# A change to a kernel

A Trainium2 kernel in raw Bass. Each change is traced through the code before it is run; then its result is given, and at the end why.

## The inputs

The reference program's inputs, by name, type and shape:

~~~text
L0_attn_x: float32 [8, 512, 128]
L0_attn_ln1_g: float32 [128]
L0_attn_ln1_b: float32 [128]
L0_attn_Wq: float32 [128, 1024]
L0_attn_Wk: float32 [128, 1024]
L0_attn_Wv: float32 [128, 1024]
L0_attn_Wo: float32 [1024, 128]
L0_attn_ln2_g: float32 [128]
L0_attn_ln2_b: float32 [128]
L0_attn_Wf1: float32 [128, 512]
L0_attn_Wf2: float32 [512, 128]
L0_ffn_gate_w: float32 [128, 8]
L0_ffn_gate_b: float32 [8]
L0_ffn_w1: float32 [8, 128, 512]
L0_ffn_b1: float32 [8, 512]
L0_ffn_w2: float32 [8, 512, 128]
L0_ffn_b2: float32 [8, 128]
~~~

## The kernel

This version passes the check below. Parts that the changes do not touch are left out, as marked.

~~~python
from contextlib import ExitStack
import concourse.bass as bass
from concourse import mybir
F32 = mybir.dt.float32
F32R = mybir.dt.float32r
BF16 = mybir.dt.bfloat16
U32 = mybir.dt.uint32
I32 = mybir.dt.int32
ALU = mybir.AluOpType
ACT = mybir.ActivationFunctionType
AX = mybir.AxisListType
P = 128
B, T, D = 8, 512, 128
CH = T // P
H, DH = 16, 64
PAIRS = H // 2
DV1 = DH + 1
# ... lines 18 to 20 left out
TOKENS = B * T
EPS_LN = 1e-5
EPS_DEN = 1e-6
WIDE = 2 * P
REGION = TOKENS + WIDE
# ... lines 26 to 29 left out
YRING = 6
EARLY = 17
DUMMY = TILES - PAIR_ROWS // WIDE
# ... lines 33 to 36 left out
TWO_ROWS = 2 * T * (B - 2)
# ... lines 38 to 40 left out
BY_PE = list(range(2, 10))
READ = 8
def build(nc, x_d, ln1_g, ln1_b, wq_d, wk_d, wv_d, wo_d, ln2_g, ln2_b, wf1_d, wf2_d,
          gate_w, gate_b, w1_d, b1_d, w2_d, b2_d, out_d):
# ... lines 45 to 47 left out
    with ExitStack() as ctx:
        def sb(name, shape, dt=F32):
            return ctx.enter_context(nc.sbuf_tensor(name, shape, dt))
        def sem(name):
            return ctx.enter_context(nc.semaphore(name))
        wq = [sb(f"wq_{k}", [P, H * DH], F32R) for k in ("hi", "lo")]
        wk = [sb(f"wk_{k}", [P, H * DH], F32R) for k in ("hi", "lo")]
        wv = [sb(f"wv_{k}", [P, H * DH], F32R) for k in ("hi", "lo")]
        wo = [sb(f"wo_{k}", [P, PAIRS * D], F32R) for k in ("hi", "lo")]
# ... lines 57 to 64 left out
        periodic = sb("periodic", [P, P + DH])
        ident, exchange = periodic[:, 0:P], periodic[:, DH:DH + P]
        causal = sb("causal", [P, 2, P])
        before = sb("before", [P, P], BF16)
        ones_b = sb("ones_b", [P, P], BF16)
        cols = sb("cols", [P, 4])
        neg_half = sb("neg_half", [P, CH])
        iota_e = sb("iota_e", [P, E])
        gw = sb("gw", [P, E])
        gb = sb("gb", [P, E])
        v_aug = sb("v_aug", [P, CH * H * DV1])
        va = v_aug[:, :].rearrange("p (c h j) -> p c h j", c=CH, h=H)
        w_in = [w2[:, n * 1024:(n + 1) * 1024] for n in range(4)]
        PARTS = [(0, 0, P), (1, 0, P), (2, 0, 512), (0, P, 1024), (1, P, 1024), (2, 512, 1024)]
        hT = [[sb(f"hT{n}_{k}", [P, T], F32R) for k in ("hi", "lo")] for n in range(2)]
        h2T = [sb(f"h2T_{k}", [P, T], F32R) for k in ("hi", "lo")]
        gT = [sb(f"gT_{k}", [P, NF, T], F32R) for k in ("hi", "lo")]
        oT = [sb(f"oT_{k}", [P, T], F32R) for k in ("hi", "lo")]
        state = sb("state", [P, CH - 1, DV1])
        routed = sb("routed", [P, CH, 2, ROW])
        work = sb("work", [P, WORK * T])
# ... lines 86 to 94 left out
        qT = [take(T) for _ in range(2)]
        kT = [take(T) for _ in range(2)]
        ktok = chunks(take(T))
        am_all = take(2 * T).rearrange("p (x s) -> p x s", s=P)
        am = [am_all[:, h * CH:(h + 1) * CH, :] for h in range(2)]
        on = chunks(take(T))
        e_q, e_k = take(T), take(T)
        xln = chunks(take(T))
        xres = chunks(take(T))
        h32 = take(T)
        g32 = [take(T)]
        behind = spot[0]
        g32 = g32 + [take(T)]
        x1_flat = take(T)
        x1 = chunks(x1_flat)
        xx1 = chunks(take(T))
        colT = take(T)
        h232 = take(T)
# ... lines 113 to 116 left out
        xg = [take(2 * ROW, 8 * T if n == 0 else None) for n in range(RING // 2)]
# ... lines 118 to 124 left out
        assert SETTLED + RING == TILES and spot[0] <= 11 * T
        le2 = take(REST * 2 * E, 12 * T).rearrange("p (t e) -> p t e", e=2 * E)
        assert spot[0] <= 13 * T
# ... lines 128 to 130 left out
        assert spot[0] <= 8 * T
        x3_all = take(B * T, ring_end)
        xc = x3_all.rearrange("p (b c d) -> p b c d", b=B, c=CH)
        assert spot[0] <= WORK * T
        z = [v_aug[:, n * 2 * T:(n + 1) * 2 * T] for n in range(4)]
# ... lines 136 to 170 left out
        m32 = sb("m32", [P, MS])
        tidx = sb("tidx", [P, TILES])
        en = sb("en", [P, TILES])
        cx = sb("cx", [P, TILES])
        second = sb("second", [P, TILES])
        tile_e = sb("tile_e", [P, TILES], I32)
        tile_r = sb("tile_r", [P, TILES], I32)
        padi = sb("padi", [P, E], U32)
        pcol = sb("pcol", [P, 1])
        padf = sb("padf", [P, 2 * E, 2])
        u_stats = sb("u_stats", [P, len(UNITS), CH, 6])
        u_mv = sb("u_mv", [P, len(UNITS), CH, 2])
        u_ve = sb("u_ve", [P, len(UNITS), CH])
        u_rs = sb("u_rs", [P, len(UNITS), CH])
        u_nmr = sb("u_nmr", [P, len(UNITS), CH])
        def ps(name, n):
            return ctx.enter_context(nc.psum_tensor(name, [P, n * 512], F32))
        bkA, bkB, bkC = (ps(n, 1)[:, :] for n in ("bank_q", "bank_k", "bank_u"))
        sc_banks = ps("banks_sc", 2)[:, :]
        o_banks = ps("banks_o", 2)[:, :]
        bkY = ps("bank_y", 1)[:, :]
        bkE, bkF = sc_banks[:, 0:512], sc_banks[:, 512:1024]
        bkG, bkH = o_banks[:, 0:512], o_banks[:, 512:1024]
        bank = [bkA, bkB, bkC, bkE, bkF, bkG, bkH, bkY]
        ld_stage = [sem(f"ld_stage{n}") for n in range(2)]
        ld_wq, ld_wk, ld_wv, ld_wo, ld_cols, ld_gate, ld_w2_b1, ld_b2 = (
            sem(n) for n in ("ld_wq", "ld_wk", "ld_wv", "ld_wo", "ld_cols", "ld_gate", "ld_w2_b1", "ld_b2"))
        wof_hi, wof_lo = sem("wof_hi"), sem("wof_lo")
        ld_xln, ld_xres = sem("ld_xln"), sem("ld_xres")
        cst, cst_dve, whi, wlo, w1hi, w1lo = (sem(n) for n in ("cst", "cst_dve", "whi", "wlo", "w1hi", "w1lo"))
        q_mm, k_mm, v_mm, sc_mm, kt_mm, u_mm, o_mm, ot_mm, wo_mm = (
            sem(n) for n in ("q_mm", "k_mm", "v_mm", "sc_mm", "kt_mm", "u_mm", "o_mm", "ot_mm", "wo_mm"))
        q_relu, q_exp, k_relu, k_exp, v_sb, kt_sb, ot_hi, yT_sb = (
            sem(n) for n in ("q_relu", "q_exp", "k_relu", "k_exp", "v_sb", "kt_sb", "ot_hi", "yT_sb"))
        q_phi, k_phi, a_msk, s_part, s_sb, o_den, o_sb, ot_lo = (
            sem(n) for n in ("q_phi", "k_phi", "a_msk", "s_part", "s_sb", "o_den", "o_sb", "ot_lo"))
        ln_st, ln_mv, ln_ve, ln_r, ln_x = ([sem(f"{a}{n}") for n in range(3)]
                                           for a in ("ln_st", "ln_mv", "ln_ve", "ln_r", "ln_x"))
        f1_mm, yt_mm, h2_mm, ff1_mm, ff2_mm, y2_mm, x3_mm, gate_mm, rank_mm = (
            sem(n) for n in ("f1_mm", "yt_mm", "h2_mm", "ff1_mm", "ff2_mm", "y2_mm", "x3_mm", "gate_mm", "rank_mm"))
        h32_sb, h_hi, h_lo, x1_sb, xx_sb, h232_sb, h2_hi, h2_lo, gelu_sb, g_hi, g_lo = (
            sem(n) for n in ("h32_sb", "h_hi", "h_lo", "x1_sb", "xx_sb", "h232_sb", "h2_hi", "h2_lo", "gelu_sb",
                             "g_hi", "g_lo"))
        y2_sb, s3_sb, x3T_sb, lg_sb, lg_st, ex_sb, tp, rk, cnt_sb, rt_sb, dup_sb, x3_st, sct = (
            sem(n) for n in ("y2_sb", "s3_sb", "x3T_sb", "lg_sb", "lg_st", "ex_sb", "tp", "rk", "cnt_sb", "rt_sb", "dup_sb",
                             "x3_st", "sct"))
        plan, nh_set, pads_dmy, dmy_st, pad_st = (sem(n) for n in ("plan", "nh_set", "pads_dmy", "dmy_st", "pad_st"))
        ld_xg = [sem(f"ld_xg{n}") for n in range(RING)]
        res_st = [sem(f"res_st{n}") for n in range(RING)]
        xt_mm, l1_mm, l2_mm, xt_hi, xt_lo, w1_now_hi, w1_now_lo, ht_a, ht_v, yb_sb, yw_sb = (
            sem(n) for n in ("xt_mm", "l1_mm", "l2_mm", "xt_hi", "xt_lo", "w1_now_hi", "w1_now_lo", "ht_a", "ht_v", "yb_sb", "yw_sb"))
        ld_x3 = sem("ld_x3")
        ld_z = [sem(f"ld_z{u}") for u in range(len(UNITS))]
        z_sum, c_sb, c_mm, c_st, c_mv, c_ve, c_r, c_nm, c_out = (
            sem(n) for n in ("z_sum", "c_sb", "c_mm", "c_st", "c_mv", "c_ve", "c_r", "c_nm", "c_out"))
        out_st = sem("out_st")
        LOW, HIGH = slice(0, DH), slice(DH, P)
# ... lines 228 to 232 left out
        PLAN_CLASSES = PLAN_EARLY + 5
        PLAN_PADS = PLAN_CLASSES + 2
        PLAN_DONE = PLAN_PADS + 16
        HALF = NF // 2
        TP_STEPS = 4
        RK_STEPS = 5
        def applied(u):
            return sum(UNITS[v][2] for v in TURN[:TURN.index(u) + 1])
        def unit_rows(u):
            ub, c, n = UNITS[u]
            return xc[:, ub, c:c + n, :]
        def unit_pairs(u, k):
            ub, c, n = UNITS[u]
            return z[ub][:, c:c + n, k, :]
        def unit_bank(u):
            bk = (bkB, bkY, bkF, bkC, bkE, bkA, bkH, bkG)[BY_PE.index(u)]
            n = UNITS[u][2]
            return bk[:, 0:n * P].rearrange("p (c d) -> p c d", c=n)
        def apart(eng):
            eng.wait_ge(nh_set, 1)
        block = ctx.enter_context(nc.Block())
        @block.sync
        def _(sp):
# ... lines 256 to 266 stand in the diff
            def sequence(b):
                if b > 0:
                    sp.wait_ge(xx_sb, b)
                    load_x(xres, b, ld_xres)
                if b + 2 < B:
                    load_xln(b + 2)
                if b + 2 < E:
                    sp.wait_ge(w1lo, b + 1)
                    sp.dma_start(stage[:, b % 2, :], w1_d[b + 2]).then_inc(ld_stage[b % 2], 16)
                if b > 0:
                    store_x3(b - 1)
            def store_x3(b):
                sp.wait_ge(ln_x[2], b + 1)
                sp.dma_start(by_chunk(x3_d[b * T:(b + 1) * T, :]), routed[:, :, 0, 0:D]).then_inc(x3_st, 16)
            load_xln(1)
            load_x(xres, 0, ld_xres)
            sp.wait_ge(wof_lo, 3)
            for e in range(2):
                sp.dma_start(stage[:, e, :], w1_d[e]).then_inc(ld_stage[e], 16)
            sp.wait_ge(wlo, len(PARTS))
            sp.dma_start(w2[:, :].rearrange("p (e t n) -> p e t n", e=E, t=NF),
                         w2_d.rearrange("e (t p) n -> p e t n", p=P)).then_inc(ld_w2_b1, 16)
            sp.dma_start(b1_cols[:, :].rearrange("p (e f) -> p e f", e=E),
                         b1_d.rearrange("e (f p) -> p e f", p=P), allow_slow_non_contiguous=True).then_inc(ld_w2_b1, 16)
            for b in range(B):
                sequence(b)
            def load_tile(t):
                n = t % RING
                at = sp.value_load(tile_r[0:1, t:t + 1], min_val=0, max_val=E * REGION + (DUMMY - 1) * WIDE)
                if t >= RING:
                    sp.wait_ge(res_st[n], 32 * (t // RING))
                sp.dma_start(xg[n], rows_d[bass.ds(at, WIDE), :].rearrange("(p k) w -> p k w", k=2)
                             ).then_inc(ld_xg[n], 16)
            sp.wait_ge(w1lo, E)
            sp.dma_start(b2_rows, b2_d.rearrange("e f -> (e f)").partition_broadcast(P)).then_inc(ld_b2, 16)
            sp.wait_ge(plan, PLAN_ROWS)
            sp.wait_ge(sct, 16 * 2 * CH * (B - 2))
            sp.wait_ge(k_phi, PAIRS * B)
# ... lines 305 to 308 left out
            sp.wait_ge(plan, PLAN_PADS)
            for e in range(E):
                at = sp.value_load(padi[0:1, e:e + 1], min_val=0, max_val=E * REGION - WIDE)
                sp.dma_start(rows_d[bass.ds(at, WIDE), :].rearrange("(p k) w -> p k w", k=2),
                             pads[:, e, :, :]).then_inc(pad_st, 16)
            load_tile(EARLY - 1)
            sp.wait_ge(plan, PLAN_DONE)
            sp.wait_ge(sct, 16 * 2 * CH * B)
            sp.wait_ge(pad_st, 16 * E)
            sp.wait_ge(dmy_st, 16)
            for t in range(EARLY, TILES):
                load_tile(t)
            def load_unit(u):
                b, c, n = UNITS[u]
                at = 2 * (b * T + c * P)
                sp.dma_start(z[b][:, c:c + n, :, :], res_d[at:at + 2 * n * P, :].rearrange(
                    "(c p k) d -> p c k d", p=P, k=2)).then_inc(ld_z[u], 16)
            def store_unit(u):
                b, c, n = UNITS[u]
                sp.wait_ge(c_out, applied(u))
                sp.dma_start(out_d[b, c * P:(c + n) * P, :].rearrange("(c p) d -> p c d", p=P),
# ... lines 330 to 332 left out
            for n in range(RING):
                sp.wait_ge(res_st[n], 32 * len(range(n, TILES, RING)))
            for u in range(B - 2, len(UNITS)):
                load_unit(u)
            for u in TURN:
                store_unit(u)
            sp.wait_ge(out_st, 16 * len(UNITS))
        @block.tensor
        def _(pe):
            def split3(out, w, wcols, m, mcols, first=True, last=True):
                pe.matmul(out, w[0][:, wcols], m[0][:, mcols], start=first, stop=False)
                pe.matmul(out, w[1][:, wcols], m[0][:, mcols], start=False, stop=False)
                return pe.matmul(out, w[0][:, wcols], m[1][:, mcols], start=False, stop=last)
            def blk(c, n=P):
                return slice(c * n, (c + 1) * n)
            ALLT = slice(0, T)
            def turn(out, src):
                for c in range(CH):
                    mm = pe.transpose(out[:, blk(c)], src(c), ident[:, :])
                return mm
            def q_proj(par, p):
                split3(bkA[:, :], wq, blk(p), hT[par], ALLT).then_inc(q_mm, 1)
            def k_proj(par, p):
                split3(bkB[:, :], wk, blk(p), hT[par], ALLT).then_inc(k_mm, 1)
            def v_proj(par, half, c, bk=bkE):
                h, out = hT[par], bk[:, :]
                pe.matmul(out, h[0][:, blk(c)], wv[0][:, blk(half, 512)], start=True, stop=False)
# ... lines 360 to 367 stand in the diff
                        mm = pe.matmul(bkB[:, blk(c)], xln[:, c, :], exchange, start=True, stop=True)
                mm.then_inc(f1_mm, 1)
            def otr(g):
                pe.wait_ge(o_sb, g + 1)
                turn(bkF, lambda c: on[:, c, :]).then_inc(ot_mm, 1)
            def wo_acc(g):
                p = g % PAIRS
                pe.wait_ge(ot_lo, g + 1)
                if p == 0 and g > 0:
                    pe.wait_ge(yT_sb, g // PAIRS)
                split3(bkY[:, :], wo, blk(p), oT, ALLT, first=(p == 0), last=(p == PAIRS - 1)).then_inc(wo_mm, 1)
            def y_t(b, out):
                pe.wait_ge(yT_sb, b + 1)
                turn(out, lambda c: colT[:, blk(c)]).then_inc(yt_mm, 1)
            def h2_t(b, out):
                pe.wait_ge(ln_x[1], b + 1)
                turn(out, lambda c: x1[:, c, :]).then_inc(h2_mm, 1)
            def ffn1(b, f, out):
                if f == 0:
                    pe.wait_ge(h2_lo, b + 1)
                split3(out[:, :], wf1, blk(f), h2T, ALLT).then_inc(ff1_mm, 1)
            def ffn2(b, out):
                for f in range(NF):
                    pe.wait_ge(g_lo, b * NF + f + 1)
# ... lines 392 to 394 left out
            def y2_t(b, out):
                pe.wait_ge(y2_sb, b + 1)
                turn(out, lambda c: colT[:, blk(c)]).then_inc(y2_mm, 1)
            def x3_t(b, out):
                pe.wait_ge(ln_x[2], b + 1)
                turn(out, lambda c: routed[:, c, 0, 0:D]).then_inc(x3_mm, 1)
            def gate(b, out):
                pe.wait_ge(x3T_sb, b + 1)
                for c in range(CH):
                    mm = pe.matmul(out[:, blk(c, E)], colT[:, blk(c)], gw[:, :], start=True, stop=True)
# ... lines 405 to 416 left out
            HEADS = [slice(h * DH, (h + 1) * DH) for h in range(2)]
            def columns(g):
                b, p = g // PAIRS, g % PAIRS
                pe.wait_ge(kt_sb, g + 1)
                pe.wait_ge(v_sb, 2 * CH * b + (CH if p < PAIRS // 2 else 2 * CH))
                for c in range(CH - 1):
                    for h, hs in enumerate(HEADS):
                        mm = pe.matmul(bkC[hs, blk(c, DV1)], ktok[:, c, hs],
# ... lines 425 to 427 left out
                for c in range(CH):
                    for h in range(2):
                        for rows in HEADS:
                            pe.matmul((bkG, bkH)[h][rows, blk(c, DV1)], am[h][:, c, rows],
                                      va[:, c, 2 * p + h, :], start=(c == 0), stop=False)
            def across(g):
                cur = g % 2
                pe.wait_ge(s_sb, g + 1)
                for c in range(1, CH):
                    if c == 2 and g + 1 < B * PAIRS:
                        pe.wait_ge(v_sb, min(CH + g + 1, 2 * CH * B))
                    for n, rows in enumerate(HEADS):
                        for h, hs in enumerate(HEADS):
                            mm = pe.matmul((bkG, bkH)[h][rows, blk(c, DV1)], qT[cur][hs, blk(2 * c + n, DH)],
                                           state[hs, c - 1, :], start=False, stop=(c == CH - 1))
                mm.then_inc(o_mm, 1)
            def scores(g):
                def part(c, n, queries):
                    at = slice(c * P + queries.start, c * P + queries.stop)
                    for h, hs in enumerate(HEADS):
                        mm = pe.matmul((bkE, bkF)[h][HEADS[n], at], kT[g % 2][hs, blk(2 * c + n, DH)],
                                       qT[g % 2][hs, at], start=True, stop=True)
                    return mm
                for c in range(0, CH, 2):
                    part(c, 0, slice(0, P))
                    part(c + 1, 1, slice(0, P))
# ... lines 454 to 456 left out
            def keys_t(g):
                for c in range(CH - 1):
                    mm = pe.transpose(bkC[:, blk(c)], kT[g % 2][:, blk(c)], ident[:, :])
                mm.then_inc(kt_mm, 1)
            def a_free(g):
                pe.wait_ge(q_phi, min(g + 2, B * PAIRS))
            def b_free(g):
                pe.wait_ge(k_phi, min(g + 2, B * PAIRS))
            def step(b, p):
                g = b * PAIRS + p
                first, last = b == 0, b == B - 1
                nxt = g + 1 < B * PAIRS
                npar, np_ = (g + 1) // PAIRS % 2, (g + 1) % PAIRS
                if g > 0:
                    columns(g - 1)
                    if p == 2 and not first:
                        a_free(g - 1)
                        y_t(b - 1, bkA)
                    if p == 3 and not last:
                        b_free(g - 1)
                        front_t(b + 1)
                    across(g - 1)
                if g == 0:
                    pe.wait_ge(k_phi, 1)
                if g > 1:
                    pe.wait_ge(ot_lo, g - 1)
# ... lines 483 to 488 stand in the diff
                    if p == 3:
                        h2_t(b - 1, bkC)
                    if p == 5:
                        y2_t(b - 1, bkB)
                    if p == 6:
                        x3_t(b - 1, bkB)
                if p == 1 and g > 1:
                    wo_acc(g - 2)
                if nxt:
                    a_read = {2: [(x1_sb, b)], 5: [(y2_sb, b)], 7: [(lg_sb, b)]}.get(p, [])
                    if p == 0 and b > 1:
                        a_read = [(cnt_sb, b)]
                    for what, count in a_read:
# ... lines 502 to 508 stand in the diff
                if nxt:
                    if p == 3 and not last:
                        pe.wait_ge(h32_sb, b + 2)
                    b_read = {5: [(s3_sb, b)], 6: [(x3T_sb, b)]}.get(p, [])
# ... lines 513 to 518 stand in the diff
                if g > 1 and p not in (1, 5, 6):
                    wo_acc(g - 2)
                if p == 3:
                    if not first:
                        pe.wait_ge(h232_sb, b)
                    keys_t(g)
                pe.wait_ge(a_msk, g + 1)
                if g == 0:
                    pe.wait_ge(wlo, 6)
                if p < CH:
                    v_proj(b % 2, 1, p)
                elif not last:
                    pe.wait_ge(h_lo, b + 2)
                    v_proj(1 - b % 2, 0, p - CH)
                if g > 0:
                    otr(g - 1)
                if not first:
                    if p == 3:
                        a_free(g)
                        ffn1(b - 1, 0, bkA)
                        b_free(g)
                        ffn1(b - 1, 1, bkB)
                        pe.wait_ge(v_sb, CH + g + 1)
                        ffn1(b - 1, 2, bkE)
                        pe.wait_ge(ot_lo, g)
                        ffn1(b - 1, 3, bkF)
                    if p == 4:
                        a_free(g)
                        ffn2(b - 1, bkA)
                    if p == 6:
                        a_free(g)
                        gate(b - 1, bkA)
                    if p == 7 and not last:
                        a_free(g)
                        ranks(b - 1, bkA)
            pe.wait_ge(cst, 3)
            front_t(0)
            pe.wait_ge(cst, CST_ALL)
            pe.wait_ge(h_lo, 1)
            pe.wait_ge(wlo, 1)
            q_proj(0, 0)
# ... lines 560 to 568 stand in the diff
            X, L, Y, R, S = bank[0], bank[2:4], bank[5:7], bank[1], bank[7]
            def expert(t):
                return pe.value_load(tile_e[0:1, t:t + 1], min_val=0, max_val=E - 1)
            def rows_t(t):
                n = t % RING
                if t >= 1:
                    pe.wait_ge(xt_lo, t)
                pe.wait_ge(ld_xg[n], 16 * (t // RING + 1))
                for k in range(2):
                    mm = pe.transpose(X[:, blk(k)], xg[n][:, k, 0:D], ident[:, :])
                mm.then_inc(xt_mm, 1)
            def layer1(t):
                pe.wait_ge(w1_now_hi, t + 1)
                pe.wait_ge(w1_now_lo, t + 1)
                pe.wait_ge(xt_lo, t + 1)
                a = xT[t % 2]
                for f in range(NF):
                    if t >= 1 and f % HALF == 0:
                        pe.wait_ge((ht_a, ht_v)[f // HALF], t)
                    out = L[f // 2][:, blk(f % 2, WIDE)]
                    split3(out, w1_now[t % 2], blk(f), a, slice(0, WIDE)).then_inc(l1_mm, 1)
            def layer2(t):
                if t >= 2:
                    pe.wait_ge(yb_sb, t - 1)
# ... lines 593 to 603 left out
            def unit_sum(u):
                pe.wait_ge(ld_z[u], 16)
                out = unit_bank(u)
                pe.matmul(out, ident[:, :], unit_pairs(u, 0), start=True, stop=False)
                pe.matmul(out, ident[:, :], unit_pairs(u, 1), start=False, stop=False)
                pe.matmul(out, ident[:, :], unit_rows(u), start=False, stop=True).then_inc(c_mm, 1)
            b = B - 1
            def ffn1_three():
                for f, bk in enumerate((bkF, R, S)):
                    ffn1(b, f, bk)
            def ffn1_last():
                pe.wait_ge(gelu_sb, b * NF + 1)
                ffn1(b, NF - 1, bkF)
# ... lines 617 to 623 left out
            g_last = B * PAIRS - 1
# ... lines 625 to 687 left out
        def _(act):
            def copy(out, src):
                return act.activation(out, src, ACT.Copy)
            def y_copy(b):
                act.wait_ge(wo_mm, PAIRS * (b + 1))
                to, at = (a.rearrange("p (c m j) -> p c m j", m=2, j=P) for a in (colT, bkY[:, :]))
                copy(to[:, :, 0, :], at[:, :, 0, :])
                copy(to[:, :, 1, 0:DH], at[:, :, 1, DH:P])
                copy(to[:, :, 1, DH:P], at[:, :, 1, 0:DH]).then_inc(yT_sb, 1)
            def front_scale(b, reuse):
# ... lines 698 to 700 left out
                act.activation(h32, bkB[:, :], ACT.Identity, bias=cols[:, 1:2], scale=cols[:, 0:1]).then_inc(h32_sb, 1)
# ... lines 702 to 704 left out
            def scale2(b, src):
                act.wait_ge(h2_mm, b + 1)
                act.activation(h232, src[:, :], ACT.Identity, bias=cols[:, 3:4], scale=cols[:, 2:3]).then_inc(h232_sb, 1)
# ... lines 708 to 714 left out
            def exp_table():
                act.activation(probe[:, 1:2], probe[:, 0:1], ACT.Exp)
            def y2_copy(b, src):
                act.wait_ge(ff2_mm, b + 1)
                copy(colT, src[:, :]).then_inc(y2_sb, 1)
            def x3_copy(b, src):
                act.wait_ge(x3_mm, b + 1)
                copy(colT, src[:, :]).then_inc(x3T_sb, 1)
# ... lines 723 to 725 left out
            def ot_high(g):
                act.wait_ge(ot_mm, g + 1)
                copy(oT[0][:, :], bkF[:, :]).then_inc(ot_hi, 1)
            def ktok_copy(g):
                act.wait_ge(kt_mm, g + 1)
                copy(ktok[:, 0:CH - 1, :], bkC[:, 0:(CH - 1) * P].rearrange("p (c d) -> p c d", c=CH - 1)
# ... lines 732 to 745 left out
            def v_copy(n, half, c, bk=bkE):
                act.wait_ge(v_mm, n)
                copy(va[:, c, half * 8:(half + 1) * 8, 0:DH],
                     bk[:, :].rearrange("p (h j) -> p h j", h=8)).then_inc(v_sb, 1)
            def step(b, p):
                g = b * PAIRS + p
                first, last = b == 0, b == B - 1
                nxt = g + 1 < B * PAIRS
                if not first:
                    if p == 4:
                        gelus(b - 1, range(NF), (bkA, bkB, bkE, bkF))
                        exp_table()
# ... lines 758 to 770 left out
                if p == 3 and not first:
                    scale2(b - 1, bkC)
                if nxt:
                    q_exps(g + 1)
                if p == 3 and not first:
                    h2_copy(b - 1)
                if nxt:
                    k_exps(g + 1)
                if p < CH:
                    v_copy(g + CH + 1, 1, p)
                elif not last:
                    v_copy(g + CH + 1, 0, p - CH)
                if g > 0:
                    ot_high(g - 1)
                if p == 2:
                    w1_high(b)
                if p == 3:
                    ktok_copy(g)
                if last and p >= CH:
                    act.wait_ge(plan, PLAN_ROWS)
                    for t in (2 * (p - CH), 2 * (p - CH) + 1):
                        e[t] = expert(t)
            e = {}
            def expert(t):
# ... lines 795 to 807 stand in the diff
            act.wait_ge(ld_wq, 16)
            part_high(0)
            act.wait_ge(ld_wk, 16)
            part_high(1)
            act.wait_ge(ld_wv, 16)
            part_high(2)
# ... lines 814 to 827 stand in the diff
                    step(b, p)
            X, L, R, S = bank[0], bank[2:4], bank[1], bank[7]
            b = B - 1
            def rows_hi(t):
                if t >= 2:
                    act.wait_ge(l1_mm, NF * (t - 1))
                act.wait_ge(xt_mm, t + 1)
                copy(xT[t % 2][0][:, :], X[:, 0:WIDE]).then_inc(xt_hi, 1)
            def hidden_relu(t):
                act.wait_ge(l1_mm, NF * t + HALF)
                for f in range(HALF):
                    ins = act.activation(hTe[t % 2][:, f, :], L[0][:, f * WIDE:(f + 1) * WIDE], ACT.Relu,
                                         bias=b1_cols[:, bass.ds(e[t] * NF + f, 1)])
                ins.then_inc(ht_a, 1)
            def w1_stage(t):
                if t >= 2:
                    act.wait_ge(l1_mm, NF * (t - 1))
                copy(w1_now[t % 2][1][:, :], w1[1][:, bass.ds(e[t] * F, F)]).then_inc(w1_now_lo, 1)
                if READ <= t + 1 < TILES and t + 1 != EARLY:
                    e[t + 1] = expert(t + 1)
            def weigh(t):
                n = t % RING
                act.wait_ge(yb_sb, t + 1)
                if t >= YRING:
                    act.wait_ge(res_st[(t - YRING) % RING], 32 * ((t - YRING) // RING + 1))
                for k in range(2):
                    ins = act.activation(yw[t % YRING][:, k, :], yb[t % 2][:, k, :], ACT.Copy, scale=xg[n][:, k, D + 1:D + 2])
                ins.then_inc(yw_sb, 1)
# ... lines 856 to 858 left out
            def apply(u):
                rows = unit_rows(u)
                src = unit_bank(u) if u in BY_PE else rows
                act.wait_ge(c_nm, TURN.index(u) + 1)
                for c in range(UNITS[u][2]):
                    act.activation(rows[:, c, :], src[:, c, :], ACT.Identity, bias=u_nmr[:, u, c:c + 1],
                                   scale=u_rs[:, u, c:c + 1]).then_inc(c_out, 1)
            def load_x3(i):
                act.dma_start(xc[:, i, :, :], x3_d[i * T:(i + 1) * T, :].rearrange("(c p) d -> p c d", p=P)
# ... lines 868 to 872 left out
            ot_high(B * PAIRS - 1)
# ... lines 874 to 890 left out
            gelus(b, (0, 1), (bkF, R))
            weigh(2)
            gelus(b, (2,), (bkF, R, S))
            rows_hi(5)
            hidden_relu(4)
            gelus(b, (NF - 1,), (bkF,) * NF)
# ... lines 897 to 930 left out
                    hidden_relu(t + 1)
                weigh(t)
                if t == EARLY + 1:
                    act.wait_ge(x3_st, 16 * B)
                    act.wait_ge(pad_st, 16 * E)
                if t in late:
                    late[t]()
            for u in TURN:
                apply(u)
        @block.vector
        def _(dve):
            e = {}
            def expert(t):
                return dve.value_load(tile_e[0:1, t:t + 1], min_val=0, max_val=E - 1)
            def f32(ap):
                return ap.bitcast(F32)
            def low(out, whole, high):
                return dve.tensor_tensor(out, whole, f32(high), ALU.subtract)
            def ln_stats(k, src, i):
                for c in range(CH):
                    ins = dve.bn_stats(stats[k][:, c, :], src[:, c, :])
                ins.then_inc(ln_st[k], 1)
                apart(dve)
                dve.wait_ge(ln_st[k], i + 1)
# ... lines 955 to 973 stand in the diff
                low(hT[par][1][:, :], h32, hT[par][0][:, :]).then_inc(h_lo, 1)
            def residual1(b, src):
                dve.wait_ge(yt_mm, b + 1)
                dve.wait_ge(ld_xres, 16 * (b + 1))
                dve.tensor_tensor(x1, bank_chunks(src), xres, ALU.add).then_inc(x1_sb, 1)
            def stats1(b):
                dve.wait_ge(x1_sb, b + 1)
                ln_stats(1, x1, b)
            def norm2(b):
                dve.wait_ge(xx_sb, b + 1)
                ln_apply(1, lambda c: x1[:, c, :], x1, b)
            def low2(b):
                dve.wait_ge(h2_hi, b + 1)
                dve.wait_ge(h232_sb, b + 1)
                low(h2T[1][:, :], h232, h2T[0][:, :]).then_inc(h2_lo, 1)
            def g_high(b, fs):
                for f in fs:
                    dve.wait_ge(gelu_sb, b * NF + f + 1)
                    dve.tensor_copy(gT[0][:, f, :], g32[f]).then_inc(g_hi, 1)
            def residual2(b, src):
                dve.wait_ge(y2_mm, b + 1)
                dve.tensor_tensor(xx1, bank_chunks(src), xx1, ALU.add).then_inc(s3_sb, 1)
            def stats2(b):
                dve.wait_ge(s3_sb, b + 1)
                ln_stats(2, xx1, b)
            def norm3(b):
                ln_apply(2, lambda c: routed[:, c, 0, 0:D], xx1, b)
            def logits(b, src):
                dve.wait_ge(gate_mm, b + 1)
                dve.tensor_tensor(lg[:, :, :], src[:, 0:CH * E].rearrange("p (c e) -> p c e", c=CH),
                                  gb[:, :].unsqueeze(1).broadcast_to([P, CH, E]), ALU.add
# ... lines 1005 to 1010 left out
            def top2(b):
                apart(dve)
                dve.wait_ge(ex_sb, b + 1)
                for c in range(CH):
                    ins = dve.max(top[:, c, :], pe_[:, c, :])
                ins.then_inc(tp, 1)
                apart(dve)
                dve.wait_ge(tp, TP_STEPS * b + 1)
                for c in range(CH):
                    ins = dve.max_index(topi[:, c, :], top[:, c, :], pe_[:, c, :])
# ... lines 1021 to 1023 left out
                for k in range(2):
                    ins = dve.tensor_tensor(onehot[:, k, :, :],
                                            topi[:, :, k:k + 1].broadcast_to([P, CH, E]),
                                            iota_e[:, :].unsqueeze(1).broadcast_to([P, CH, E]), ALU.is_equal)
                ins.then_inc(tp, 1)
# ... lines 1029 to 1032 left out
            def place(b, src):
                dve.wait_ge(rank_mm, b + 1)
                dve.tensor_tensor(rank[:, :, :], src[:, 0:CH * E].rearrange("p (c e) -> p c e", c=CH),
# ... lines 1036 to 1038 left out
                dve.tensor_tensor(base[:, :], src[:, CH * E:(CH + 1) * E], base[:, :], ALU.add).then_inc(cnt_sb, 1)
# ... lines 1040 to 1042 left out
                dve.tensor_scalar(dest[:, :, :], dest[:, :, :], float(2 * T), None, ALU.add).then_inc(rk, 1)
# ... lines 1044 to 1055 left out
            def ot_low(g):
                dve.wait_ge(ot_hi, g + 1)
                low(oT[1][:, :], bkF[:, :], oT[0][:, :]).then_inc(ot_lo, 1)
# ... lines 1059 to 1064 left out
            def normalise(g):
# ... lines 1066 to 1069 left out
                dve.tensor_scalar(den4, o4[:, :, :, DH], EPS_DEN, None, ALU.max).then_inc(o_den, 1)
# ... lines 1071 to 1073 left out
                dve.tensor_tensor(on.rearrange("p c (h j) -> p h c j", h=2), o4[:, :, :, 0:DH],
                                  rden[:, :].rearrange("p (h c) -> p h c", h=2).unsqueeze(3).broadcast_to(
                                      [P, 2, CH, DH]), ALU.mult).then_inc(o_sb, 1)
            def states(g):
                dve.wait_ge(u_mm, g + 1)
                for c in range(CH - 1):
                    u = bkC[:, c * DV1:(c + 1) * DV1]
                    if c == 0:
                        ins = dve.tensor_copy(state[:, 0, :], u)
                    else:
                        ins = dve.tensor_tensor(state[:, c, :], u, state[:, c - 1, :], ALU.add)
                    if c < CH - 2:
                        ins.then_inc(s_part, 1)
                        dve.wait_ge(s_part, 2 * g + c + 1)
                ins.then_inc(s_sb, 1)
# ... lines 1089 to 1091 left out
            def step(b, p):
                g = b * PAIRS + p
                first, last = b == 0, b == B - 1
                nxt = g + 1 < B * PAIRS
# ... lines 1096 to 1160 left out
            def then(ins):
                planned[0] += 1
                ins.then_inc(plan, 1)
# ... lines 1164 to 1174 left out
            def rows_of(lt, at, n):
                then(dve.tensor_reduce(cx[:, 0:n], lt, AX.X, ALU.add))
                then(dve.tensor_tensor(cx[:, 0:n], tidx[:, 0:n], cx[:, 0:n], ALU.subtract))
                if at > 0:
# ... lines 1179 to 1183 left out
                then(dve.scalar_tensor_tensor(out=tile_r[:, at:at + n], in0=en[:, 0:n], scalar=float(REGION),
                                              in1=cx[:, 0:n], op0=ALU.mult, op1=ALU.add))
                then(dve.tensor_scalar(tile_e[:, at:at + n], en[:, 0:n], float(E - 1), None, ALU.min))
# ... lines 1187 to 1219 left out
                then(dve.tensor_scalar(padi[:, :], base[:, :], pcol[:, 0:1], None, ALU.add))
                assert planned[0] == PLAN_PADS, planned
            dve.memset(start[:, 2 * E:2 * E + 1], 0.0)
            dve.memset(probe[:, :], 0.0)
            dve.memset(neg_half[:, :], -0.5).then_inc(nh_set, 1)
            dve.memset(den[:, :], 1.0).then_inc(cnt_sb, 1)
            dve.memset(va[:, :, :, DH:DV1], 1.0).then_inc(cst_dve, 1)
            def part_low(n):
                m, a, z_ = PARTS[n]
                dve.wait_ge(whi, n + 1)
                w = (wq, wk, wv)[m]
                low(w[1][:, a:z_], w_in[m][:, a:z_], w[0][:, a:z_]).then_inc(wlo, 1)
            def v_first(c, bk):
                dve.wait_ge(v_mm, c + 1)
                dve.tensor_copy(va[:, c, 0:8, 0:DH], bk[:, :].rearrange("p (h j) -> p h j", h=8)).then_inc(v_sb, 1)
            front_stats(0)
            front_apply(0)
            for n in range(3):
                part_low(n)
            front_low(0, 0)
            part_low(3)
            dve.wait_ge(cst, CST_ALL)
            dve.tensor_scalar(base[:, :], iota_e[:, :], float(REGION), None, ALU.mult)
# ... lines 1243 to 1249 stand in the diff
            for b in range(B):
                for p in range(PAIRS):
                    step(b, p)
            X, L, Y, R, S = bank[0], bank[2:4], bank[5:7], bank[1], bank[7]
            b = B - 1
            def rows_lo(t):
                dve.wait_ge(xt_hi, t + 1)
                low(xT[t % 2][1][:, :], X[:, 0:WIDE], xT[t % 2][0][:, :]).then_inc(xt_lo, 1)
            def w1_stage(t):
                if t >= 2:
                    dve.wait_ge(l1_mm, NF * (t - 1))
                dve.tensor_copy(w1_now[t % 2][0][:, :], w1[0][:, bass.ds(e[t] * F, F)]).then_inc(w1_now_hi, 1)
                if READ <= t + 1 < TILES and t + 1 != EARLY:
                    e[t + 1] = expert(t + 1)
            def hidden_relu(t):
                dve.wait_ge(l1_mm, NF * (t + 1))
                for f in range(HALF, NF):
                    ins = dve.tensor_scalar(hTe[t % 2][:, f, :], L[1][:, (f - HALF) * WIDE:(f - HALF + 1) * WIDE],
                                            b1_cols[:, bass.ds(e[t] * NF + f, 1)], 0.0, ALU.add, ALU.max)
                ins.then_inc(ht_v, 1)
            def bias2(t):
                if t >= 2:
                    dve.wait_ge(yw_sb, t - 1)
# ... lines 1273 to 1294 left out
            def unit_stats(u):
# ... lines 1296 to 1300 left out
                for c in range(n):
                    ins = dve.bn_stats(u_stats[:, u, c, :], rows[:, c, :])
                ins.then_inc(c_st, 1)
                apart(dve)
                dve.wait_ge(c_st, nth)
                for c in range(n):
                    ins = dve.bn_aggr(u_mv[:, u, c, :], u_stats[:, u, c, :])
                ins.then_inc(c_mv, 1)
# ... lines 1309 to 1315 left out
            g_last = B * PAIRS - 1
# ... lines 1317 to 1415 left out
        def _(pool):
# ... lines 1417 to 1431 left out
            def duplicate(b):
                nth = count(b + 1)
                apart(pool)
                pool.wait_ge(ln_x[2], nth)
# ... lines 1436 to 1452 left out
            pool.wait_ge(nh_set, 1)
            n = [0]
            def then(ins, wait=True):
                n[0] += 1
                ins.then_inc(cst, 1)
# ... lines 1458 to 1460 left out
            then(pool.affine_select(out=ident[:, :], in_=ident[:, :], compare_op=ALU.not_equal, fill=1.0, base=0,
                                    pattern=[[-1, P]], channel_multiplier=1), False)
            then(pool.affine_select(out=periodic[:, P:P + DH], in_=periodic[:, P:P + DH], compare_op=ALU.not_equal,
                                    fill=1.0, base=0, pattern=[[-1, DH]], channel_multiplier=1), False)
# ... lines 1465 to 1468 left out
            then(pool.affine_select(out=causal[:, 1, LOW], in_=causal[:, 1, LOW], compare_op=ALU.is_ge, fill=1.0,
                                    base=DH - 1, pattern=[[0, DH]], channel_multiplier=-1), False)
            then(pool.affine_select(out=causal[:, 1, HIGH], in_=causal[:, 1, HIGH], compare_op=ALU.is_ge, fill=0.0,
                                    base=-DH, pattern=[[0, DH]], channel_multiplier=1), False)
# ... lines 1473 to 1492 left out
            def split_rest(n, w, src):
                pool.tensor_copy(w[0][:, :], src).then_inc(wof_hi, 1)
                pool.wait_ge(wof_hi, n + 1)
                pool.tensor_tensor(w[1][:, :], src, w[0][:, :].bitcast(F32), ALU.subtract).then_inc(wof_lo, 1)
            pool.wait_ge(ld_wo, 16)
            split_rest(0, wo, w_in[3])
            pool.wait_ge(ld_stage[0], 16)
            split_rest(1, wf1, stage[:, 0, :])
            def sequence(b):
                def paced(c):
                    if b > 1:
                        pool.wait_ge(sc_mm, b * PAIRS + c + 1)
# ... lines 1505 to 1567 left out
def kernel(**inputs):
# ... lines 1569 to 1577 left out
    args.append(nc.dram_tensor("out", (B, T, D), F32, kind="ExternalOutput").ap())
# ... lines 1579 to 1581 left out
~~~

## The check

Each version is built for the chip and then run in the instruction-level simulator with its race detector on. The run must end, and the outputs must be finite and agree with the reference within bounds. A version can fail by a data race, a semaphore race, a deadlock, NaN or inf, wrong values, a read of memory that it has not written, or a refusal by the build. The simulator fills memory that was never written with NaN and refuses most reads of bytes that still belong to an earlier tile. The race detector takes semaphore waits and drains, with what follows from them, as order. Queue order serves between TensorE's matmuls and transposes, except in the row-tile case below; on another engine it does not order a compute instruction's write after an earlier compute instruction's read, whatever the distance. It also counts as data races, when nothing orders them, two engines on one PSUM bank and 32-partition quadrant, reads included; two matmuls from different row tiles of one tiling mode into one bank and quadrant; and two Pool instructions in which different Q7 cores both read or both write the same 16 partitions, the cores being counted from each operand's start partition. A wait on an engine's compute instruction covers its earlier compute instructions. Most reads of SBUF or PSUM bytes last written under another tensor's name are refused, padding included.

## Change 1, to the kernel above

~~~diff
--- before.py
+++ after.py
@@ -256,11 +256,19 @@
             def load_x(tile, b, done):
                 sp.dma_start(tile, by_chunk(x_d[b])).then_inc(done, 16)
             load_x(xln, 0, ld_xln)
-            sp.dma_start(w_in[0], wq_d).then_inc(ld_wq, 16)
-            sp.dma_start(w_in[1], wk_d).then_inc(ld_wk, 16)
+            sp.dma_start(w_in[0][:, 0:P], wq_d[:, 0:P]).then_inc(ld_wq, 16)
+            sp.dma_start(w_in[1][:, 0:P], wk_d[:, 0:P]).then_inc(ld_wk, 16)
+            sp.dma_start(w_in[0][:, P:H * DH], wq_d[:, P:H * DH]).then_inc(ld_wq, 16)
+            sp.dma_start(w_in[1][:, P:H * DH], wk_d[:, P:H * DH]).then_inc(ld_wk, 16)
+            sp.dma_start(w_in[3].rearrange("p (t n) -> p t n", t=PAIRS),
+                         wo_d.rearrange("(t p) n -> p t n", p=P)).then_inc(ld_wo, 16)
             sp.dma_start(stage[:, 0, :], wf1_d).then_inc(ld_stage[0], 16)
             sp.dma_start(stage[:, 1, :].rearrange("p (t n) -> p t n", t=NF),
                          wf2_d.rearrange("(t p) n -> p t n", p=P)).then_inc(ld_stage[1], 16)
+            sp.dma_start(cols[:, 2:3], ln2_g.rearrange("(p o) -> p o", o=1)).then_inc(ld_gate, 16)
+            sp.dma_start(cols[:, 3:4], ln2_b.rearrange("(p o) -> p o", o=1)).then_inc(ld_gate, 16)
+            sp.dma_start(gw[:], gate_w).then_inc(ld_gate, 16)
+            sp.dma_start(gb[:], gate_b.partition_broadcast(P)).then_inc(ld_gate, 16)
             def load_xln(b):
                 sp.wait_ge(f1_mm, b)
                 load_x(xln, b, ld_xln)
@@ -360,8 +368,8 @@
                 pe.matmul(out, h[1][:, blk(c)], wv[0][:, blk(half, 512)], start=False, stop=False)
                 pe.matmul(out, h[0][:, blk(c)], wv[1][:, blk(half, 512)], start=False, stop=True).then_inc(v_mm, 1)
             def front_t(b):
-                pe.wait_ge(ln_x[0], b + 1)
                 for c in range(CH):
+                    pe.wait_ge(ln_x[0], c + 1 if b == 0 else CH + b)
                     if c % 2 == 0:
                         mm = pe.transpose(bkB[:, blk(c)], xln[:, c, :], ident)
                     else:
@@ -483,6 +491,8 @@
                 if p == 4 and not first:
                     pe.wait_ge(gelu_sb, b * NF)
                 scores(g)
+                if g == 0:
+                    v_proj(0, 0, CH - 1, bkY)
                 if p != 3:
                     keys_t(g)
                 if not first:
@@ -502,7 +512,7 @@
                         if not first:
                             pe.wait_ge(what, count)
                     if g == 0:
-                        pe.wait_ge(wlo, 5)
+                        pe.wait_ge(wlo, 4)
                     q_proj(npar, np_)
                 if p in (5, 6):
                     wo_acc(g - 2)
@@ -513,6 +523,8 @@
                     for what, count in b_read:
                         if not first:
                             pe.wait_ge(what, count)
+                    if g == 0:
+                        pe.wait_ge(wlo, 5)
                     k_proj(npar, np_)
                 if g == 2:
                     pe.wait_ge(wof_lo, 1)
@@ -560,9 +572,8 @@
             pe.wait_ge(wlo, 2)
             k_proj(0, 0)
             pe.wait_ge(wlo, 3)
-            for c in range(CH):
-                v_proj(0, 0, c, (bkC, bkE, bkF, bkG)[c])
-            pe.wait_ge(v_sb, CH)
+            for c in range(CH - 1):
+                v_proj(0, 0, c, (bkC, bkG, bkH)[c])
             for b in range(B):
                 for p in range(PAIRS):
                     step(b, p)
@@ -795,13 +806,10 @@
                 return act.value_load(tile_e[0:1, t:t + 1], min_val=0, max_val=E - 1)
             act.dma_start(cols[:, 0:1], ln1_g.rearrange("(p o) -> p o", o=1)).then_inc(ld_cols, 16)
             act.dma_start(cols[:, 1:2], ln1_b.rearrange("(p o) -> p o", o=1)).then_inc(ld_cols, 16)
-            act.dma_start(w_in[2], wv_d).then_inc(ld_wv, 16)
-            act.dma_start(cols[:, 2:3], ln2_g.rearrange("(p o) -> p o", o=1)).then_inc(ld_gate, 16)
-            act.dma_start(cols[:, 3:4], ln2_b.rearrange("(p o) -> p o", o=1)).then_inc(ld_gate, 16)
-            act.dma_start(w_in[3].rearrange("p (t n) -> p t n", t=PAIRS),
-                          wo_d.rearrange("(t p) n -> p t n", p=P)).then_inc(ld_wo, 16)
-            act.dma_start(gw[:], gate_w).then_inc(ld_gate, 16)
-            act.dma_start(gb[:], gate_b.partition_broadcast(P)).then_inc(ld_gate, 16)
+            for at in (slice(0, T), slice(T, 2 * T)):
+                act.dma_start(w_in[2][:, at], wv_d[:, at]).then_inc(ld_wv, 16)
+            act.wait_ge(nh_set, 1)
+            exp_table()
             def part_high(n):
                 m, a, z_ = PARTS[n]
                 copy((wq, wk, wv)[m][0][:, a:z_], w_in[m][:, a:z_]).then_inc(whi, 1)
@@ -814,14 +822,17 @@
             act.wait_ge(ld_cols, 16 * 2)
             front_scale(0, False)
             front_high(0, 0)
+            act.wait_ge(ld_wq, 16 * 2)
             part_high(3)
             q_exps(0)
             k_exps(0)
+            act.wait_ge(ld_wk, 16 * 2)
             part_high(4)
+            act.wait_ge(cst_dve, 1)
+            v_copy(3, 0, 2, bkH)
+            act.wait_ge(ld_wv, 16 * 2)
             part_high(5)
-            act.wait_ge(cst_dve, 1)
-            for c in (2, 3):
-                v_copy(c + 1, 0, c, (bkC, bkE, bkF, bkG)[c])
+            v_copy(4, 0, 3, bkY)
             act.wait_ge(ld_gate, 16 * 4)
             for b in range(B):
                 for p in range(PAIRS):
@@ -955,19 +966,20 @@
                 for c in range(CH):
                     ins = dve.bn_aggr(mv[k][:, c, :], stats[k][:, c, :])
                 ins.then_inc(ln_mv[k], 1)
-            def ln_apply(k, out, src, i):
+            def ln_apply(k, out, src, i, each=False):
                 dve.wait_ge(ln_r[k], i + 1)
                 for c in range(CH):
                     ins = dve.tensor_scalar(out(c), src[:, c, :], mv[k][:, c, 0:1], rstd[k][:, c:c + 1],
                                             ALU.subtract, ALU.mult)
-                ins.then_inc(ln_x[k], 1)
+                    if each or c == CH - 1:
+                        ins.then_inc(ln_x[k], 1)
             def bank_chunks(bk):
                 return bk[:, :].rearrange("p (c d) -> p c d", c=CH)
             def front_stats(b):
                 dve.wait_ge(ld_xln, 16 * (b + 1))
                 ln_stats(0, xln, b)
             def front_apply(b):
-                ln_apply(0, lambda c: xln[:, c, :], xln, b)
+                ln_apply(0, lambda c: xln[:, c, :], xln, b, each=(b == 0))
             def front_low(b, par):
                 dve.wait_ge(h_hi, b + 1)
                 dve.wait_ge(h32_sb, b + 1)
@@ -1243,7 +1255,7 @@
             q_phis(0, 0)
             v_first(0, bkC)
             k_phis(0, 0)
-            v_first(1, bkE)
+            v_first(1, bkG)
             part_low(4)
             part_low(5)
             dve.wait_ge(dmy_st, 16)
~~~

### Trace

1. The diff, in order.
- SP: wq and wk load as columns 0:128 and then 128:1024, two DMAs each on `ld_wq` and `ld_wk`. The wo, ln2, `gw` and `gb` loads move here with `ld_wo` and `ld_gate`.
- PE `front_t`: the `ln_x[0]` wait becomes one per chunk.
- PE step 0: a `v_proj(0, 0, 3, bkY)` follows `scores(0)`. The `wlo` waits become 4 before `q_proj` and 5 before `k_proj`.
- PE prologue: three v projections go to bkC, bkG, bkH, and `wait_ge(v_sb, CH)` is removed.
- ACT: wv loads in two halves on `ld_wv`, an early `exp_table()` is added, second-load waits of 32 are added, and the v copies read bkH and bkY.
- DVE: `ln_apply` can increment per chunk, and `v_first(1)` reads bkG.

2. Do the split loads cover the bytes? `H * DH` is 1024 and `P` is 128, so wq and wk are covered without overlap. `T` is 512, so the wv slices are 0:512 and 512:1024. PARTS 0 and 1 read columns 0:128, PARTS 3 and 4 read 128:1024, and PARTS 2 and 5 read the wv halves. Shapes and bounds hold.

3. Which increments meet each load wait? SP issues `w_in[0][:, 0:P]` with `.then_inc(ld_wq, 16)`, then wk part 0, then `w_in[0][:, P:H * DH]` with `.then_inc(ld_wq, 16)`. No wait separates them. ACT runs `act.wait_ge(ld_wq, 16)` and then `part_high(0)`, which reads columns 0:128. The semaphore can reach 32. The Trainium skill's DMA page says that a DMA's 16 is a sum over SDMA engines that finish separately, and that with two DMAs in flight on one semaphore a wait for the first can pass on completions of the second. For example, 12 from the first and 4 from the second make 16 while four engines' share of columns 0:128 has not landed. Issue order on SP does not exclude that, since the same page gives no completion order per issuing engine.

4. Is the second DMA held back somewhere? Between the two wq loads there is only the wk load. ACT waits for 16 before `part_high(0)` and for 32 only before `part_high(3)`, and SP waits for neither. `ld_wk` has the same form with `wait_ge(ld_wk, 16)` before `part_high(1)`. `ld_wv` has it on the ACT queue: both halves are issued in a loop, then `act.wait_ge(ld_wv, 16)` precedes `part_high(2)`. Nothing printed closes it at any of the three.

5. How do other printed loads treat this? `ld_stage` has one semaphore per half and its refill is behind `w1lo`. `load_xln` waits on `f1_mm`, and `load_x(xres, ...)` on `xx_sb`. `ld_xg` and `ld_z` are per slot or unit. The four loads of `ld_gate` are waited for in full, 64. The scatter pacing behind `sct` is left out and is not guessed. The three new partial waits lack any such gate.

6. Does the chunked `ln_x[0]` keep its counts? For b = 0 DVE adds one after each chunk, 1 to 4, and PE waits c + 1. For b = 1 one increment brings 5, and PE waits CH + 1 = 5. For b = 7 it is 11 = CH + 7. The counts agree in the printed lines.

7. Can PE overwrite a v bank after losing `wait_ge(v_sb, CH)`? In step 0 `scores(0)` writes bkE and bkF, which no prologue v projection uses now. `keys_t(0)` writes bkC, which `v_first(0, bkC)` reads. PE passes `pe.wait_ge(k_phi, 1)` first, and DVE increments that in `k_phis(0, 0)` after `v_first(0)`. Completion of the later DVE instruction covers the earlier one, so bkC is closed.

8. bkG and bkH are next written by the matmuls of `o`. Step 1 enters `columns(0)`, which waits for `v_sb` 4, and `across(0)` comes after. Could four be reached without `v_first(1, bkG)`? ACT's fifth-projection copy also increments `v_sb`, but that projection waits for `a_msk` 1, produced in the DVE step after `v_first(1)`. By then both DVE increments exist, and ACT adds copies 3 and 4 in order. Four therefore means chunks 0 to 3.

9. bkY receives `v_proj(0, 0, 3, bkY)` and is read by `v_copy(4, 0, 3, bkY)`, which waits for `v_mm` 4. Its next writer is `wo_acc(0)` at g = 2, behind step 1's `v_sb` wait. The fifth projection reaches `v_mm` 5, matching `v_copy(g + CH + 1, ...)` at g = 0.

10. Is there a cycle? ACT runs `q_exps(0)` and `k_exps(0)` before it waits for projection 4, so `k_phi` 1 and `scores(0)` can follow. DVE reaches `part_low(4)` and `part_low(5)` on `whi` 5 and 6; ACT's `part_high(5)` stands before `v_copy(4)`. `q_proj` needs columns 128:256 of wq, which is part 3, and waits for `wlo` 4; `k_proj` needs part 4 and waits for 5. Half 1 of wv still follows `wlo` 6. There is no cycle in this.

11. Does early `exp_table()` read set bytes? DVE sets `probe` before `memset(neg_half)` raises `nh_set`, and ACT waits for `nh_set` 1. It closes. The w2 load over `w_in` still waits for `wof_lo` 3 and `wlo` 6, so the moved wo load finds its reader finished. The moved loads are plain SBUF copies, legal from SP.

12. Weighing: bank reuse and matmul counts close. The exposed places are the waits at 16 on `ld_wq`, `ld_wk` and `ld_wv`, each reachable by a mix of two unordered DMAs' increments. The first met is `ld_wq`, before `part_high(0)`. A data race on columns 0:128 of `w_in[0]` is its consequence, so the semaphore itself is the likelier first report. The remaining doubt is whether DMAs of one queue are taken as ordered by the detector. The forecast is a semaphore race.

Verdict before the run: it fails with a semaphore race (chance of passing: 19 in 100).

### Result

The version failed with a semaphore race.

~~~text
SemaphoreRace: Activation (I-9175) waits for semaphore $102 ld_wq >= 16, which can be met by SP (I-53) (incremented it to 16) and also by SP (I-55) (incremented it to 32): on hardware the wait may pass after either.
~~~

## Trying a fix

Step 3 found this fault: the message's `ld_wq >= 16` is ACT's wait, and I-53 and I-55 are SP's two `ld_wq` loads, raising it to 16 and 32. Step 4's `ld_wk` and `ld_wv` repeat it. Each second load needs a semaphore of its own.

~~~diff
--- before.py
+++ after.py
@@ -196,4 +196,5 @@
         ld_wq, ld_wk, ld_wv, ld_wo, ld_cols, ld_gate, ld_w2_b1, ld_b2 = (
             sem(n) for n in ("ld_wq", "ld_wk", "ld_wv", "ld_wo", "ld_cols", "ld_gate", "ld_w2_b1", "ld_b2"))
+        ld_wq_rest, ld_wk_rest, ld_wv_rest = (sem(n) for n in ("ld_wq_rest", "ld_wk_rest", "ld_wv_rest"))
         wof_hi, wof_lo = sem("wof_hi"), sem("wof_lo")
         ld_xln, ld_xres = sem("ld_xln"), sem("ld_xres")
@@ -259,6 +260,6 @@
             sp.dma_start(w_in[0][:, 0:P], wq_d[:, 0:P]).then_inc(ld_wq, 16)
             sp.dma_start(w_in[1][:, 0:P], wk_d[:, 0:P]).then_inc(ld_wk, 16)
-            sp.dma_start(w_in[0][:, P:H * DH], wq_d[:, P:H * DH]).then_inc(ld_wq, 16)
-            sp.dma_start(w_in[1][:, P:H * DH], wk_d[:, P:H * DH]).then_inc(ld_wk, 16)
+            sp.dma_start(w_in[0][:, P:H * DH], wq_d[:, P:H * DH]).then_inc(ld_wq_rest, 16)
+            sp.dma_start(w_in[1][:, P:H * DH], wk_d[:, P:H * DH]).then_inc(ld_wk_rest, 16)
             sp.dma_start(w_in[3].rearrange("p (t n) -> p t n", t=PAIRS),
                          wo_d.rearrange("(t p) n -> p t n", p=P)).then_inc(ld_wo, 16)
@@ -807,6 +808,6 @@
             act.dma_start(cols[:, 0:1], ln1_g.rearrange("(p o) -> p o", o=1)).then_inc(ld_cols, 16)
             act.dma_start(cols[:, 1:2], ln1_b.rearrange("(p o) -> p o", o=1)).then_inc(ld_cols, 16)
-            for at in (slice(0, T), slice(T, 2 * T)):
-                act.dma_start(w_in[2][:, at], wv_d[:, at]).then_inc(ld_wv, 16)
+            for at, done in ((slice(0, T), ld_wv), (slice(T, 2 * T), ld_wv_rest)):
+                act.dma_start(w_in[2][:, at], wv_d[:, at]).then_inc(done, 16)
             act.wait_ge(nh_set, 1)
             exp_table()
@@ -823,13 +824,13 @@
             front_scale(0, False)
             front_high(0, 0)
-            act.wait_ge(ld_wq, 16 * 2)
+            act.wait_ge(ld_wq_rest, 16)
             part_high(3)
             q_exps(0)
             k_exps(0)
-            act.wait_ge(ld_wk, 16 * 2)
+            act.wait_ge(ld_wk_rest, 16)
             part_high(4)
             act.wait_ge(cst_dve, 1)
             v_copy(3, 0, 2, bkH)
-            act.wait_ge(ld_wv, 16 * 2)
+            act.wait_ge(ld_wv_rest, 16)
             part_high(5)
             v_copy(4, 0, 3, bkY)
~~~

Each of the six weight loads now has one semaphore and one wait for its full 16, so no other load can fill a count. Early parts still start before the later columns land. The patch adds three semaphores; the total rests on `RING` and `UNITS`, which are not printed, but likely stays within the 256 on the core, of which some are reserved. The moved v banks and the lost `v_sb` wait were not necessarily tested by the stopped run. Their counts close in the printed lines, so a pass is likelier. Chance of passing: 82 in 100.

The patched version read memory that it had not written, or went out of bounds.

~~~text
RuntimeError: Attempt to read data for psum tensor banks_sc (id: 4) accessed memory that's partially uninitialized
~~~

### A second try, on top of the first

The first fault is gone: no semaphore race is reported, and another fault that it hid now shows. `banks_sc` is `bkE` and `bkF`. `scores(0)` writes `part(c, 0, ...)` and `part(c + 1, 1, ...)` over all 128 queries; left-out lines 454 to 456 likely write only half the queries of the other parts, leaving 64 by 64 corners that the mask, likely, reads whole and discards. Before the change the prologue filled both banks with the projections of chunks 1 and 2. The change's `(bkC, bkG, bkH)[c]` took those writes away, so at g = 0 the corners hold nothing. A repair can give both banks finite contents before `scores(0)`. Returning the projections there would make `scores(0)` wait for their copies again; a DVE memset does not.

~~~diff
--- before.py
+++ after.py
@@ -1238,4 +1238,6 @@
             dve.memset(den[:, :], 1.0).then_inc(cnt_sb, 1)
             dve.memset(va[:, :, :, DH:DV1], 1.0).then_inc(cst_dve, 1)
+            dve.memset(bkE, 0.0)
+            dve.memset(bkF, 0.0)
             def part_low(n):
                 m, a, z_ = PARTS[n]
~~~

PE first writes these banks in `scores(0)`, after `pe.wait_ge(k_phi, 1)`. DVE raises that count later than the memsets, so the wait covers them, and the scores' own semaphore orders the readers. Each memset is fp32 over one bank, and `start=True` makes the scores overwrite whatever the bits say. The risk left is a reader in left-out lines, or another fault in the v banks that the stopped run never reached; both look small. Chance of passing: 84 in 100.

The patched version passed the check.

The passing run confirms that nothing unwritten in `banks_sc` is read any more; the patched version was not run on a chip. It cures both faults: separate counts for the loads, defined contents for the banks. The try's half-width parts and whole-width mask rest on left-out lines, as does the order of the readers. The patch puts two more DVE instructions before `front_stats(0)`; which of the two memsets is needed was not tested alone. The first try says that each second load needs a semaphore of its own; one semaphore would also serve if the second load were held back until the first load's 16 had been waited for.

## Why change 1 failed

Two rules decide. By the Trainium skill's DMA page, one DMA's 16 is summed over SDMA engines that finish separately, so a later DMA's completions can fill an earlier one's count. Before the change each of wq, wk and wv was one DMA with its own semaphore, and a wait for 16 counted the whole load. A chip could copy stale columns into `wq`, so it could be harmed too; that was not run.

The second rule comes from the check: a read of bytes never written can fail the run, even where the values are likely to be masked off afterwards. A bank that is written only in part before a wider read depends on some earlier write of the remaining bytes. The v projections of chunks 1 and 2 were that write, besides their own purpose. Moving them to other banks removed it, and no wait could show that.

The trace in hindsight. The forecast was right about the first report, a semaphore race. Steps 3 and 4 decided it, and both hold.

The trace missed the second fault. Step 7 notes that no prologue v projection uses bkE or bkF now, but asks only whether something is overwritten, not whether `scores(0)` fills the banks for their readers. Step 12's "bank reuse and matmul counts close" therefore covers overwriting and not initial contents.

Step 5 is incomplete: it puts the refill of `stage` behind `w1lo`, but the first refill is behind `sp.wait_ge(wof_lo, 3)`, and only the later ones are behind `w1lo`. The verdict does not rest on it. The counts stand when redone: `ln_x[0]` reaches 5 for b = 1 and 11 for b = 7, and `v_mm` is 5 for the copy at g = 0.

The first result settles the doubt in step 12 for this case: the detector does not take the increments of these two DMAs of one queue on `ld_wq` as ordered. Step 8 treats the writers of bkG; the passing run reports nothing there.

To carry over. When one load is split into two DMAs so that a consumer can start on the first part, check whether both increment the same semaphore with nothing holding back the second. If so, a wait for 16 does not show that the first part has landed. When a write is moved to another bank, check also whether a later reader of the old bank relied on it for bytes that nothing else writes.
